# A change to a kernel

A Trainium2 kernel in raw Bass. Each change is traced through the code before it is run; then its result is given, and at the end why.

## The inputs

From the reference program:

~~~python
kernel_name = 'mk_gnn_resnorm_d4_gnn_r8_0df0b2'
~~~

The reference program's inputs, by name, type and shape:

~~~text
x: float32 [12500, 48]
src: int32 [400000]
dst: int32 [400000]
edge_attr_32: float32 [400000, 32]
edge_attr_40: float32 [400000, 40]
edge_weight: float32 [400000]
node_type_119: int32 [12500]
node_vec: float32 [12500]
L0_gnn_W1: float32 [128, 128]
L0_gnn_b1: float32 [128]
L0_gnn_W2: float32 [128, 48]
L0_gnn_b2: float32 [48]
L1_gnn_W: float32 [48, 48]
L1_gnn_b: float32 [48]
L2_gnn_W: float32 [48, 48]
L2_gnn_b: float32 [48]
L3_gnn_W1: float32 [48, 40]
L3_gnn_b1: float32 [48]
L3_gnn_W2: float32 [48, 48]
L3_gnn_b2: float32 [48]
L3_gnn_emb: float32 [119, 32]
L3_gnn_adaptW: float32 [32, 32]
L3_gnn_gamma: float32 [48]
L3_gnn_beta: float32 [48]
~~~

## The kernel

This version passes the check below. Parts that the changes do not touch are left out, as marked.

~~~python
import concourse.bass as bass
from concourse import mybir
from concourse.alu_op_type import AluOpType as ALU
from contextlib import ExitStack
import math
F32, BF16, I32, I16 = mybir.dt.float32, mybir.dt.bfloat16, mybir.dt.int32, mybir.dt.int16
ACT = mybir.ActivationFunctionType
AX = mybir.AxisListType.X
ds = bass.ds
P = 128
CT = 5
NCH = 5
GT = CT * NCH
WN = 32
GE = GT * P
CE = CT * P
F = 48
H0 = 128
EA, EB = 32, 40
NTYPE, G = 119, 32
BW = H0 + G
YW = F + G
MW = F + 1
CUTOFF = 6.0
LN_EPS = 1e-5
BANK = 512
AHEAD = 3
ROUND_BIT = 512
GROUPS = (40, 28, 20, 15, 12, 10)
# ... lines 30 to 35 stand in the diff
    def __init__(self, n, e):
        self.N, self.E = n, e
        self.NT = e // P
        self.NG = e // GE
        assert self.NG * GE == e and self.NG <= P
        self.NB = -(-n // P)
        self.NP = self.NB * P
        self.NR = self.NP // WN
        assert self.NR <= ROUND_BIT
        assert sum(GROUPS) == self.NG
        self.begin = [sum(GROUPS[:q]) for q in range(PARTS)]
        self.TAIL = -(-(GROUPS[-1] * GT + self.NB) // RT)
        self.steps = GROUPS[1:] + (self.TAIL,)
        self.step0 = [sum(self.steps[:q]) for q in range(PARTS)]
        assert all(n * GT + self.NB <= k * RT for n, k in zip(GROUPS, self.steps))
        self.NS = sum(self.steps)
        self.ZT = -(-self.NS * RT // self.NG)
        self.TT = self.ZT * self.NG
        assert P * self.TT < 1 << 24 and max(self.steps) <= P
        self.CB = max(k for k in range(1, 8) if self.NB % k == 0)
        self.NC = self.NB // self.CB
def links(eng, sem, base=0):
    count = [0]
    def link(ins):
        count[0] += 1
        ins.then_inc(sem, 1)
        eng.wait_ge(sem, base + count[0])
    return link
def bc(ap, shape):
    return ap.to_broadcast(shape)
def gnn(nc, a, out):
    pl = Plan(*a["size"])
    N, E, NT, NG, NB, NP = pl.N, pl.E, pl.NT, pl.NG, pl.NB, pl.NP
    def dram(name, shape, dt=F32):
        return nc.dram_tensor(name, shape, dt, kind="Internal").ap()
    d = dict(
        ids16=dram("ids16", [1, E], I16),
        meta=dram("meta", [NG, NCH + 1], I32),
        atab=dram("atab", [NP, H0]),
        btab=dram("btab", [NP, BW]),
        esrc=dram("esrc", [P, NT, G]),
        degs=dram("degs", [NB, P]),
        y1=dram("y1", [NP, F]),
        y2=dram("y2", [NP, YW]),
        htab=dram("htab", [NP, MW]),
        gates=dram("gates", [P, NT, F]),
        hist=dram("hist", [P, PARTS, CT * NB]),
        order=dram("order", [P * pl.TT, OW]),
        blocks=dram("blocks", [pl.NS, RT], I32),
    )
    ctx = ExitStack()
    with ctx:
        def sb(name, shape, dt=F32):
            return ctx.enter_context(nc.sbuf_tensor(name, shape, dt))
        r = dict(
            x=sb("x", [P, NB, F]),
            iota_row=sb("iota_row", [P, P]),
            iota_row_bf=sb("iota_row_bf", [P, P], BF16),
            iota_p=sb("iota_p", [P, 1]),
            ident=sb("ident", [P, P]),
            meta=sb("meta_row", [1, NG, NCH + 3], I32),
            basef=sb("basef", [P, NG + 1, NCH]),
            outdeg=sb("outdeg", [P, NB]),
            indeg=sb("indeg", [P, NB]),
            ci=sb("ci", [P, NB]),
            dis=sb("dis", [P, NB]),
            mult=sb("mult", [P, NB]),
            acc=sb("acc", [P, NP]),
            regs={}, kept={},
        )
        r["agg"] = r["acc"]
        assert 2 * NB * MW <= NP
        ps = ctx.enter_context(nc.psum_tensor("ps", [P, 8 * BANK], F32))
        with nc.sbuf_tensor("degrow", [1, NP], F32) as degrow:
            r["degrow"] = degrow
            prologue(nc, pl, a, d, r, ps)
            pass0(nc, pl, a, d, r, ps)
            epilogue0(nc, pl, a, d, r, ps)
        r["uidx"] = sb("uidx", [P, NT], I32)
        r["lof"] = sb("lof", [P, NT], BF16)
# ... lines 116 to 133 left out
    def sb(self, name, shape, dt=F32):
        return self.ctx.enter_context(self.nc.sbuf_tensor(f"{self.name}_{name}", shape, dt))
# ... lines 136 to 140 left out
def prologue(nc, pl, a, d, r, ps):
# ... lines 142 to 148 left out
    with Stage(nc, "pro") as s:
        flat = s.sb("flat", [P, NT], I32)
        flat16 = s.sb("flat16", [P, NT], I16)
        grp = s.sb("grp", [NG, GE], I32)
        lo = s.sb("lo", [NG, NCH])
        hi = s.sb("hi", [NG, NCH])
        rng = s.sb("rng", [NG, NCH], I32)
        rnd = s.sb("rnd", [NG, 2])
        out = s.sb("out", [NG, M], I32)
        row = s.sb("row", [1, NG, M], I32)
        rowf = s.sb("rowf", [1, 4, NG])
        bas = s.sb("bas", [P, NG, M], I32)
        ones = s.sb("ones", [1, NG])
        xt = s.sb("xt", [KX, 2, CN])
        zb = s.sb("zb", [NTYPE, 2, CN], I32)
# ... lines 164 to 252 left out
        def _(pe):
# ... lines 254 to 256 left out
            for c in range(NC):
# ... lines 258 to 261 left out
                for h, (first, end) in enumerate(HALVES):
                    if c:
                        pe.wait_ge(taken, (c - 1) * 2 + h + 1)
                    for j in range(first, end):
# ... lines 266 to 271 left out
        def _(act):
            copy = nc.scalar.activation
            def load(c):
                act.dma_start(zb[:, c % 2, :], a["types"][:, c * CN:(c + 1) * CN].to_broadcast([NTYPE, CN])).then_inc(z_in[c % 2], 16)
                act.dma_start(xt[0:F, c % 2, :], a["xT"][:, c * CN:(c + 1) * CN]).then_inc(xt_in[c % 2], 16)
# ... lines 277 to 282 left out
            load(0)
            load(1)
            act.wait_ge(embp, 1)
            copy(embc[:, G:2 * G], ps[0:NTYPE, 7 * BANK:7 * BANK + G], ACT.Copy).then_inc(embr, 1)
            for c in range(NC):
# ... lines 288 to 293 left out
                for h, (first, end) in enumerate(HALVES):
                    act.wait_ge(mm, c * 2 + h + 1)
                    copy(sta[:, k, first:end, :], bank[:, first:end, 0:H0], ACT.Copy)
                    copy(stb[:, k, first:end, :], bank[:, first:end, H0:H0 + BW], ACT.Copy)
                    copy(stp[:, k, first:end, :], bank[:, first:end, 2 * H0 + G:2 * H0 + 2 * G], ACT.Copy).then_inc(taken, 1)
# ... lines 299 to 302 left out
                if c + 2 < NC:
                    load(c + 2)
# ... lines 305 to 308 left out
def load_group(eng, who, pl, r, g):
    if who not in r["regs"]:
        r["regs"][who] = [eng.alloc_register(f"{who}_meta{i}") for i in range(NCH + 3)]
    regs = r["regs"][who]
    eng.load(regs, r["meta"][0:1, ds(g, 1), :])
    most = pl.NG * pl.NR
    limits = [(0, pl.NP - WN)] * NCH + [(1, pl.NR), (0, most), (0, most)]
    if who not in r["kept"]:
        r["kept"][who] = [eng.alloc_register(f"{who}_kept{i}") for i in range(2)]
    kept = r["kept"][who]
    for count, reg in zip(kept, regs[NCH + 1:]):
        eng.reg_alu(count, reg, 2 ** most.bit_length() - 1, ALU.bitwise_and)
    v = [eng.snap(reg, min_val=lo, max_val=hi) for reg, (lo, hi) in zip(regs[0:NCH + 1] + kept, limits)]
# ... lines 322 to 329 left out
def pass0(nc, pl, a, d, r, ps):
# ... lines 331 to 338 left out
    with Stage(nc, "l0") as s:
        sd = s.sb("sd", [P, GT, 2], I32)
# ... lines 341 to 353 left out
        slo = s.sb("slo", [P, GT], I32)
        shi = s.sb("shi", [P, GT], I32)
# ... lines 356 to 595 left out
def per_block(column, count):
    return bc(column.rearrange("p (b o) -> p b o", o=1), [P, count, F])
# ... lines 598 to 724 left out
def pass1(nc, pl, a, d, r, ps):
    NG, NB, TT = pl.NG, pl.NB, pl.TT
    MOST = max(pl.steps)
    assert GROUPS[0] == RT
# ... lines 729 to 738 left out
    cuts = sorted(set(pl.begin + [NB, NG]))
    segments = [(lo, hi, [q for q in range(PARTS) if pl.begin[q] <= lo][-1]) for lo, hi in zip(cuts, cuts[1:])]
    with Stage(nc, "l1") as s:
        sd = s.sb("sd", [P, GT, 2], I32)
# ... lines 743 to 746 left out
        digits = s.sb("digits", [P, 2, GT], I32)
# ... lines 748 to 751 left out
        ranki = s.sb("ranki", [P, GT], I32)
        place = s.sb("place", [P, 2, GT], I32)
# ... lines 754 to 759 left out
        tiles = s.sb("tiles", [P, PARTS, NB], I32)
# ... lines 761 to 764 left out
        tile_no = s.sb("tile_no", [P, RT])
        begun = s.sb("begun", [MOST, PARTS, NB])
        block_no = s.sb("block_no", [MOST, PARTS, RT])
        blk = s.sb("blk", [MOST, PARTS, RT], I32)
# ... lines 769 to 803 left out
        def _(sp):
# ... lines 805 to 830 left out
            for q, (step0, steps) in enumerate(zip(pl.step0, pl.steps)):
                sp.dma_start(d["blocks"][step0:step0 + steps, :], blk[0:steps, q, :]).then_inc(blk_out, 16)
# ... lines 833 to 894 left out
        def _(dve):
# ... lines 896 to 914 left out
            prep(v.memset(blk[:, :, :], 0))
            prep(v.tensor_scalar(tile_p[:, :], r["iota_p"][:, :], float(RT), None, ALU.mult))
            prep(v.tensor_scalar(tile_no[:, :], r["iota_row"][:, 0:RT], tile_p[:, :], None, ALU.add))
# ... lines 918 to 933 left out
            def group(g, part, turning):
# ... lines 935 to 976 left out
                v.tensor_scalar(r["uidx"][:, ds(g * GT, GT)], rowf[:, :], float(pl.step0[part] * RT), None, ALU.add).then_inc(self_rank, 1)
# ... lines 978 to 995 left out
            for lo, hi, part in segments:
                if lo == 0:
                    dve.wait_ge(acc_zero, 4)
                if lo == GROUPS[0]:
                    dve.wait_ge(blk_ready, GROUPS[0])
                    v.tensor_scalar(blk[:, :, :], block_no[:, :, :], float(MW), float(-MW), ALU.mult, ALU.add).then_inc(blk_ready, 1)
# ... lines 1002 to 1101 left out
            sp.dma_start(b1[:, :], a["b_1"].rearrange("(o h) -> o h", o=1).to_broadcast([P, F])).then_inc(w_in, 16)
            for c, (b, k) in enumerate(runs):
                sp.wait_ge(y_ready, c + 1)
                sp.dma_start(d["y2"][b * P:(b + k) * P, 0:F].rearrange("(b p) f -> p b f", p=P), y[:, b:b + k, :]).then_inc(y_out, 16)
            sp.wait_ge(y_out, n * 16)
        @block.tensor
        def _(pe):
            pe.wait_ge(w_in, 32)
            for c, (b, k) in enumerate(runs):
                if c >= 2:
                    pe.wait_ge(taken, c - 1)
                for j in range(k):
                    last = nc.tensor.matmul(um[c % 2][:, j, :], acc[0:F, (b + j) * P:(b + j + 1) * P], wt[:, :], start=True, stop=True)
                last.then_inc(mm, 1)
        @block.gpsimd
        def _(pool):
            for c, (b, k) in enumerate(runs):
                pool.wait_ge(normed, c + 1)
                nc.gpsimd.tensor_tensor(y[:, b:b + k, :], x[:, b:b + k, :], per_block(r["dis"][:, b:b + k], k), ALU.mult).then_inc(y_ready, 1)
        @block.scalar
        def _(act):
            act.wait_ge(deg_ready, 1)
            nc.scalar.activation(root[:, :], deg1[:, :], ACT.Sqrt).then_inc(root_ready, 1)
            act.wait_ge(eps_set, 1)
            for c in range(n + 1):
                if c < n:
                    b, k = runs[c]
                    act.wait_ge(centred, c + 1)
                    if c >= 2:
                        act.wait_ge(var_ready, c - 1)
                    nc.scalar.activation(sq[:, c % 2, 0:k, :], x[:, b:b + k, :], ACT.Square).then_inc(sq_ready, 1)
                if c:
                    b, k = runs[c - 1]
                    act.wait_ge(var_ready, c)
                    nc.scalar.activation(std[:, b:b + k], squares[:, b:b + k], ACT.Sqrt, bias=eps[:, :], scale=1.0 / F).then_inc(std_ready, 1)
        @block.vector
        def _(dve):
            v = nc.vector
            v.memset(eps[:, :], LN_EPS).then_inc(eps_set, 1)
            v.tensor_scalar(deg1[:, :], r["indeg"][:, :], 1.0, None, ALU.max).then_inc(deg_ready, 1)
            dve.wait_ge(root_ready, 1)
            v.reciprocal(cj[:, :], root[:, :]).then_inc(cj_ready, 1)
            dve.wait_ge(cj_ready, 1)
            dve.wait_ge(w_in, 32)
            def centre(c):
                b, k = runs[c]
                xs, us = x[:, b:b + k, :], u[:, c % 2, 0:k, :]
                dve.wait_ge(mm, c + 1)
                v.tensor_tensor(us, um[c % 2][:, 0:k, :], per_block(cj[:, b:b + k], k), ALU.mult).then_inc(taken, 1)
                dve.wait_ge(taken, c + 1)
                v.tensor_tensor(us, us, bc(b1[:, None, :], [P, k, F]), ALU.add).then_inc(shifted, 1)
                dve.wait_ge(shifted, c + 1)
                v.scalar_tensor_tensor(xs, us, 0.0, xs, ALU.max, ALU.add).then_inc(added, 1)
                dve.wait_ge(added, c + 1)
                v.tensor_reduce(total[:, b:b + k], xs, AX, ALU.add).then_inc(summed, 1)
                dve.wait_ge(summed, c + 1)
                v.scalar_tensor_tensor(xs, per_block(total[:, b:b + k], k), -1.0 / F, xs, ALU.mult, ALU.add).then_inc(centred, 1)
            def variance(c):
                b, k = runs[c]
                dve.wait_ge(sq_ready, c + 1)
                v.tensor_reduce(squares[:, b:b + k], sq[:, c % 2, 0:k, :], AX, ALU.add).then_inc(var_ready, 1)
            def scale(c):
                b, k = runs[c]
                xs = x[:, b:b + k, :]
                dve.wait_ge(std_ready, c + 1)
                v.reciprocal(rstd[:, b:b + k], std[:, b:b + k]).then_inc(self_v, 1)
                dve.wait_ge(self_v, c + 1)
                v.tensor_tensor(xs, xs, per_block(rstd[:, b:b + k], k), ALU.mult).then_inc(normed, 1)
            for c in range(n + 2):
                if c < n:
                    centre(c)
                if 1 <= c <= n:
                    variance(c - 1)
                if c >= 2:
                    scale(c - 2)
def pass2(nc, pl, a, d, r, ps):
    scatter_pass(nc, pl, a, d, r, ps, 2)
def pass3(nc, pl, a, d, r, ps):
    scatter_pass(nc, pl, a, d, r, ps, 3)
def load_places(eng, who, pl, r, blk, n, first, count):
# ... lines 1182 to 1188 stand in the diff
    READ0 = GROUPS[0]
    gated = layer == 3
    table = d["htab"] if gated else d["y2"]
    LW = MW if gated else YW
    SET = NCH * LW
    look = [ps[:, c * BANK:c * BANK + CT * LW].rearrange("p (t f) -> p t f", f=LW) for c in range(NCH)]
    red = [ps[:, (NCH + k) * BANK:(NCH + k) * BANK + RB[0] * MW] for k in range(2)]
    count_row = ps[:, 7 * BANK:7 * BANK + P]
    first = [sum(RB[:b]) for b in range(len(RB))]
    WIDE = NB * MW
    agg = r["agg"]
    order = d["order"].rearrange("(p t) f -> p t f", t=TT)
    LAST = len(RB) - 1
    with Stage(nc, f"l{layer}") as s:
        dstb = s.sb("dstb", [WN, 2 * GE], I16)
        msg = s.sb("msg", [P, GT, OW])
        win = s.sb("win", [WN, 2 * SET])
        oht = s.sb("oht", [WN, GE])
        nid = s.sb("nid", [WN, NCH])
# ... lines 1208 to 1214 stand in the diff
        spare = agg[:, 2 * WIDE:pl.NP].bitcast(BF16)
        parts = [spare[:, 3 * first[b] * MW:3 * (first[b] + RB[b]) * MW].rearrange("p (i k f) -> p i k f", i=3, f=MW) for b in range(len(RB))]
        hi_made, rest_made, mid_made, lo_made = (s.sem(k) for k in ("hi_made", "rest_made", "mid_made", "lo_made"))
        TAIL0 = NG - READ0
        ids_in = s.sem("ids_in")
        edge_in = s.sem("edge_in")
        sc = [s.sem(f"sc{c}") for c in range(NCH)]
        win_in = s.sem("win_in")
        win_used = s.sem("win_used")
        oht_ready = s.sem("oht_ready")
        look_ready = s.sem("look_ready")
        look_taken = s.sem("look_taken")
        look_zero = s.sem("look_zero")
        self_nid = s.sem("self_nid")
        u_ready = s.sem("u_ready")
        group_done = s.sem("group_done")
        zeros_set = s.sem("zeros_set")
        agg_zero = s.sem("agg_zero")
        count_set = s.sem("count_set")
        ord_in = [s.sem(f"ord_in{b}") for b in range(len(RB))]
        blk_in = s.sem("blk_in")
        ohs_ready, red_ready, agg_added = s.sem("ohs_ready"), s.sem("red_ready"), s.sem("agg_added")
        if gated:
            gin = s.sb("gin", [P, 2, GT, F])
            gate = s.sb("gate", [P, GT, MW])
            cwg = s.sb("cwg", [P, GT])
            cwa = s.sb("cwa", [P, GT])
            coef_ready, gate_ready = s.sem("coef_ready"), s.sem("gate_ready")
        else:
            esr = s.sb("esr", [P, 2, GT, G])
            prod = s.sb("prod", [P, GT, G])
            logit_made = s.sem("logit_made")
        block = s.block()
        @block.sync
        def _(sp):
            def load_order(n):
# ... lines 1251 to 1257 stand in the diff
                    sp.dma_start(ordb[b][:, :, :], order[:, ds(n * RT + first[b], RB[b]), :]).then_inc(ord_in[b], 16)
            def load_edges(g):
                starts, rounds, before, _last = load_group(sp, "sp", pl, r, g)
                sp.wait_ge(group_done, g + 1)
                sp.nop(nofuse=True)
                sp.dma_start(dstb[:, ds((g % 2) * GE, GE)], d["ids16"][0:1, ds(g * GE, GE)].to_broadcast([WN, GE])).then_inc(ids_in, 16)
                with sp.Fori(0, rounds) as k:
                    w = before + k
                    sp.wait_ge(win_used, w + 1)
                    sp.nop(nofuse=True)
                    for c in range(NCH):
                        sp.dma_start(win[:, ds((w % 2) * SET + c * LW, LW)], table[ds(window_at(nc, pl, starts[c], k), WN), :]).then_inc(win_in, 16)
                    sp.wait_ge(win_in, (w + 1) * 16 * NCH)
                    sp.nop(nofuse=True)
                if gated:
                    sp.dma_start(gin[:, ds(g % 2, 1), :, :].rearrange("p o t f -> p (o t f)"), d["gates"][:, ds(g * GT, GT), :].rearrange("p t f -> p (t f)")).then_inc(edge_in, 16)
                else:
                    sp.dma_start(esr[:, ds(g % 2, 1), :, :].rearrange("p o t f -> p (o t f)"), d["esrc"][:, ds(g * GT, GT), :].rearrange("p t f -> p (t f)")).then_inc(edge_in, 16)
                sp.wait_ge(ids_in, (g + 1) * 16)
                sp.wait_ge(edge_in, (g + 1) * 16)
                sp.nop(nofuse=True)
            with sp.Fori(0, READ0) as g:
                load_edges(g)
            for part in range(1, PARTS):
                begin = pl.begin[part]
                with sp.Fori(begin, begin + 1) as g:
                    load_edges(g)
                    for c in range(NCH):
                        sp.wait_ge(sc[c], begin * CT * 16 + 16)
                    load_order(g - READ0)
                with sp.Fori(begin + 1, begin + GROUPS[part]) as g:
                    load_edges(g)
                    load_order(g - READ0)
            for c in range(NCH):
                sp.wait_ge(sc[c], NG * CT * 16 + 16)
            def load_last(n):
# ... lines 1294 to 1300 stand in the diff
                    sp.wait_ge(ohs_ready, (n - 1) * len(RB) + b + 1)
                    sp.nop(nofuse=True)
                    sp.dma_start(ordb[b][:, :, :], order[:, ds(n * RT + first[b], RB[b]), :]).then_inc(ord_in[b], 16)
            with sp.Fori(TAIL0, TAIL0 + 1) as n:
                load_order(n)
            with sp.Fori(TAIL0 + 1, pl.NS) as n:
                load_last(n)
        @block.gpsimd
        def _(pool):
            pool.wait_ge(zeros_set, 1)
            for c in range(NCH):
                pool.dma_start(ordb[0][0:1, c, 0:1], zero[0:1, 0:1]).then_inc(sc[c], 16)
            pool.memset(agg[:, 0:2 * WIDE], 0.0).then_inc(agg_zero, 1)
            with pool.Fori(0, NG) as g:
                for c in range(NCH):
                    pool.wait_ge(u_ready, g * NCH + c + 1)
                    if gated:
                        pool.wait_ge(look_taken, g * NCH + c + 1)
                    pool.nop(nofuse=True)
                    for t in range(c * CT, (c + 1) * CT):
                        pool.indirect_dma_start(d["order"], bass.IndirectOffsetOnAxis(ap=uring[:, t:t + 1], axis=0),
                                                msg[:, t, :], None).then_inc(sc[c], 16)
            for c in range(NCH):
                pool.wait_ge(sc[c], NG * CT * 16 + 16)
            with pool.Fori(TAIL0, pl.NS) as n:
                m = (n - TAIL0) * len(RB)
                def less_hi(b):
                    pool.wait_ge(hi_made, m + b + 1)
                    nc.gpsimd.tensor_tensor(ordb[b][:, :, 0:MW], ordb[b][:, :, 0:MW], parts[b][:, 0, :, :], ALU.subtract).then_inc(rest_made, 1)
                def less_mid(b):
                    pool.wait_ge(mid_made, m + b + 1)
                    nc.gpsimd.tensor_tensor(parts[b][:, 2, :, :], ordb[b][:, :, 0:MW], parts[b][:, 1, :, :], ALU.subtract).then_inc(lo_made, 1)
                less_hi(0)
                for b in range(1, len(RB)):
                    less_hi(b)
                    less_mid(b - 1)
                less_mid(LAST)
        @block.vector
        def _(dve):
            v = nc.vector
            dve.sem_inc(group_done, 2)
            dve.sem_inc(self_nid, 1)
            dve.sem_inc(agg_added, RT + 2)
            dve.sem_inc(blk_in, 16)
            v.memset(zero[:, :], 0.0)
            if gated:
                v.memset(gate[:, :, :], 1.0)
            else:
                dve.sem_inc(logit_made, 1)
                v.memset(msg[:, :, :], 0.0)
            v.tensor_copy(count_row, r["iota_row"][:, :]).then_inc(count_set, 1)
            for c in range(NCH):
                link = v.memset(look[c], 0.0)
            link.then_inc(count_set, 1)
            dve.wait_ge(count_set, 2)
            dve.sem_inc(zeros_set, 1)
            def block_digits(n, b):
                lo = ordb[b][:, :, MW:OW]
                dve.wait_ge(ord_in[b], (n + 1) * 16)
                v.tensor_tensor(ohs[b][:, :, :], bc(count_row[:, None, :], [P, RB[b], P]), bc(lo, [P, RB[b], P]), ALU.is_equal).then_inc(ohs_ready, 1)
            def last_digits(n, b):
                lo = ordb[b][:, :, MW:OW]
                dve.wait_ge(ord_in[b], (n + 1) * 16)
                dve.wait_ge(red_ready, n * len(RB) + b + 1)
                v.tensor_tensor(ohsb[b][:, :, :], bc(count_row[:, None, :], [P, RB[b], P]), bc(lo, [P, RB[b], P]), ALU.is_equal).then_inc(ohs_ready, 1)
            def block_sums(n, b):
                if b == 0:
                    dve.wait_ge(blk_in, (n + 2) * 16)
                    dve.wait_ge(agg_zero, 1)
                places = load_places(dve, "place", pl, r, blk, n, first[b], RB[b])
                dve.wait_ge(red_ready, n * len(RB) + b + 1 + len(RB))
                for k in range(RB[b]):
                    nth = first[b] + k
                    dve.wait_ge(agg_added, n * RT + nth + (RT + 1 if nth else RT + 2))
                    cols = agg[:, ds(places[k] + (nth % 2) * WIDE, MW)]
                    v.tensor_tensor(cols, cols, red[b % 2][:, k * MW:(k + 1) * MW], ALU.add).then_inc(agg_added, 1)
            def group(g, reading, late, head):
                n = g - READ0
                _starts, rounds, before, last = load_group(dve, "dve", pl, r, g)
                dve.wait_ge(self_nid, before + g + 1)
# ... lines 1381 to 1446 left out
        def _(pe):
# ... lines 1448 to 1450 left out
            pe.sem_inc(red_ready, len(RB))
            pe.wait_ge(zeros_set, 1)
            def block_reduce(n, b):
                pe.wait_ge(ohs_ready, n * len(RB) + b + 1)
                pe.wait_ge(ord_in[b], (n + 1) * 16)
                pe.wait_ge(agg_added, n * RT + RT + 2 + (first[b - 1] if b >= 2 else first[b + 2] - RT if b == 0 else 0))
                for k in range(RB[b]):
# ... lines 1458 to 1460 left out
            def last_reduce(n, b):
                pe.wait_ge(ohs_ready, n * len(RB) + b + 1)
                pe.wait_ge(lo_made, (n - TAIL0) * len(RB) + b + 1)
                pe.wait_ge(agg_added, n * RT + RT + 2 + (first[b - 1] if b >= 2 else first[b + 2] - RT if b == 0 else 0))
                for k in range(RB[b]):
# ... lines 1466 to 1486 left out
            with pe.Fori(READ0, NG) as g:
                look_up(g)
                for b in range(len(RB)):
                    block_reduce(g - READ0, b)
            with pe.Fori(TAIL0, pl.NS) as n:
                for b in range(len(RB)):
                    last_reduce(n, b)
        @block.scalar
        def _(act):
# ... lines 1496 to 1525 left out
            with act.Fori(TAIL0, pl.NS) as n:
                def take_hi(b):
                    act.wait_ge(ord_in[b], (n + 1) * 16)
                    act.wait_ge(red_ready, n * len(RB) + b + 1)
                    nc.scalar.activation(parts[b][:, 0, :, :], ordb[b][:, :, 0:MW], ACT.Copy).then_inc(hi_made, 1)
                def take_mid(b):
                    act.wait_ge(rest_made, (n - TAIL0) * len(RB) + b + 1)
                    nc.scalar.activation(parts[b][:, 1, :, :], ordb[b][:, :, 0:MW], ACT.Copy).then_inc(mid_made, 1)
                take_hi(0)
                for b in range(1, len(RB)):
# ... lines 1536 to 1862 left out
~~~

## The check

Each version is built for the chip and then run in the instruction-level simulator with its race detector on. The run must end, and the outputs must be finite and agree with the reference within bounds. A version can fail by a data race, a semaphore race, a deadlock, NaN or inf, wrong values, a read of memory that it has not written, or a refusal by the build. The simulator fills memory that was never written with NaN and refuses most reads of bytes that still belong to an earlier tile. The race detector takes semaphore waits and drains, with what follows from them, as order. Queue order serves between TensorE's matmuls and transposes, except in the row-tile case below; on another engine it does not order a compute instruction's write after an earlier compute instruction's read, whatever the distance. It also counts as data races, when nothing orders them, two engines on one PSUM bank and 32-partition quadrant, reads included; two matmuls from different row tiles of one tiling mode into one bank and quadrant; and two Pool instructions in which different Q7 cores both read or both write the same 16 partitions, the cores being counted from each operand's start partition. A wait on an engine's compute instruction covers its earlier compute instructions. Most reads of SBUF or PSUM bytes last written under another tensor's name are refused, padding included.

## Change 1, to the kernel above

~~~diff
--- before.py
+++ after.py
@@ -30,6 +30,7 @@
 PARTS = len(GROUPS)
 OW = MW + 1
 RB = (10, 10, 10, 10)
+LINE = 16
 RT = sum(RB)
 RUN = 10
 class Plan:
@@ -1182,7 +1183,7 @@
     if who not in r["regs"]:
         r["regs"][who] = [eng.alloc_register(f"{who}{i}") for i in range(max(RB))]
     regs = r["regs"][who][0:count]
-    eng.load(regs, blk[0:1, ds(n % 2, 1), first:first + count])
+    eng.load(regs, blk[0:1, ds(n % 2, 1), first // count, 0:count])
     return [eng.snap(reg, min_val=0, max_val=(pl.NB - 1) * MW) for reg in regs]
 def scatter_pass(nc, pl, a, d, r, ps, layer):
     NG, NB, NT, TT = pl.NG, pl.NB, pl.NT, pl.TT
@@ -1208,7 +1209,8 @@
         uring = s.sb("uring", [P, GT], I32)
         zero = s.sb("zero", [P, 1])
         ordb = [s.sb(f"ordb{b}", [P, RB[b], OW]) for b in range(len(RB))]
-        blk = s.sb("blk", [1, 2, RT], I32)
+        assert len(set(RB)) == 1 and RB[0] <= LINE
+        blk = s.sb("blk", [1, 2, len(RB), LINE], I32)
         ohs = [s.sb(f"ohs{b}", [P, RB[b], P]) for b in range(len(RB))]
         ohsb = [ohs[b][:, 0:RB[b] // 2, :].bitcast(BF16).rearrange("p k (j n) -> p (k j) n", n=P) for b in range(len(RB))]
         assert all(k % 2 == 0 for k in RB) and 2 * (pl.NP - 2 * WIDE) >= 3 * RT * MW
@@ -1251,7 +1253,7 @@
                 sp.wait_ge(agg_added, n * RT + 2)
                 sp.wait_ge(blk_in, (n + 1) * 16)
                 sp.nop(nofuse=True)
-                sp.dma_start(blk[:, ds(n % 2, 1), :].rearrange("q s k -> q (s k)"), d["blocks"][ds(n, 1), :]).then_inc(blk_in, 16)
+                sp.dma_start(blk[:, ds(n % 2, 1), :, 0:RB[0]].rearrange("q s b k -> (q s) b k"), d["blocks"][ds(n, 1), :].rearrange("o (b k) -> o b k", k=RB[0])).then_inc(blk_in, 16)
                 for b in range(len(RB)):
                     sp.wait_ge(red_ready, n * len(RB) + b + 1)
                     sp.nop(nofuse=True)
@@ -1294,7 +1296,7 @@
                 sp.wait_ge(agg_added, n * RT + 2)
                 sp.wait_ge(blk_in, (n + 1) * 16)
                 sp.nop(nofuse=True)
-                sp.dma_start(blk[:, ds(n % 2, 1), :].rearrange("q s k -> q (s k)"), d["blocks"][ds(n, 1), :]).then_inc(blk_in, 16)
+                sp.dma_start(blk[:, ds(n % 2, 1), :, 0:RB[0]].rearrange("q s b k -> (q s) b k"), d["blocks"][ds(n, 1), :].rearrange("o (b k) -> o b k", k=RB[0])).then_inc(blk_in, 16)
                 for b in range(len(RB)):
                     sp.wait_ge(lo_made, (n - (TAIL0 + 1)) * len(RB) + b + 1)
                     sp.nop(nofuse=True)
~~~

### Trace

1. Hunks in order.
- Constants: `LINE = 16` is added; `RB = (10, 10, 10, 10)`, so RT = 40.
- `load_places`: the register load now reads `blk[0:1, ds(n % 2, 1), first // count, 0:count]`, where it read `first:first + count` of a row of RT.
- Tile: `blk` goes from `[1, 2, 40]` to `[1, 2, 4, 16]` I32, with an assert on RB.
- `load_order`: the DMA writes `blk[:, ds(n % 2, 1), :, 0:10]` as `(q s) b k` from `d["blocks"]` row n as `o b k`; semaphore `blk_in`, +16.
- `load_last`: the same DMA.

2. Names. `blk` in `scatter_pass` is a stage tensor, distinct from `pass1`'s `blk` of shape `[MOST, PARTS, RT]`, which still writes `d["blocks"]` as `[steps, RT]`. `LINE` is module level and defined before use. The assert: set(RB) = {10}, length 1, 10 <= 16. It holds.

3. Indices of the read. Calls are `load_places(dve, "place", pl, r, blk, n, first[b], RB[b])`, with first = 0, 10, 20, 30 and count = 10. `first // count` = 0, 1, 2, 3. Block b of the row, elements 10b..10b+9, is written to `[slot, b, 0:10]` by the DMA. For b = 2 the old read was 20:30; the new one is line 2, columns 0:10, holding source 20..29. The values agree. Registers: max(RB) = 10, regs[0:10]; the load gives 10 words.

4. Shape of the load's pattern. `blk[0:1, ds(n % 2, 1), first // count, 0:count]` mixes a dynamic slice, an integer index and a static slice. The integer drops a dimension: [1, 1, 10]. The old pattern was also [1, 1, 10], and `eng.load(regs, r["meta"][0:1, ds(g, 1), :])` has that form too. Integer indices after a `ds` do not occur elsewhere in the printed lines, but integers and dynamic slices each do: `ordb[0][0:1, c, 0:1]`, and `gin[:, ds(g % 2, 1), :, :]`. The static offset is 16b, added to the dynamic 64·(n % 2). Both slots lie within 128 elements.

5. Shape of the DMA. Destination `blk[:, ds(n % 2, 1), :, 0:10]` is [1, 1, 4, 10], steps 64 for s, 16 for b, 1 for k. The rearrange `q s b k -> (q s) b k` merges q (count 1) and s (count 1). Could the merge be refused? The old line was `q s k -> q (s k)`, merging s with a contiguous k. Here q has the partition step of one row, 128 elements, and s has 64 with count 1: 128 is not 64·1 by stride. A merge of (q s) needs step(q) = step(s)·count(s) in a strict rule: 64·1 = 64 against 128. With both counts 1 the step has no effect, so a rule that drops size-1 dims accepts. A printed analogue is `gin[:, ds(g % 2, 1), :, :].rearrange("p o t f -> p (o t f)")`: there o has count 1 and step GT·F, contiguous with t, so it passes the strict rule also. The partition merge is different in kind: it puts s into dim 0.

6. What dim 0 becomes. If the merge takes s's step, dim 0 has step 64 and count 1, rather than the row step 128. The Trainium skill's SBUF page says compute engines need dim 0 to step exactly one row; the statement is about compute operands, and its DMA page says the DGE takes the partition from dim 0. With count 1 no step is ever taken, so the start address decides: partition 0, offset 64·(n % 2). The bytes written would be right. Whether the builder accepts the merge is not shown; nothing printed refuses it.

7. Source. `d["blocks"][ds(n, 1), :]` is [1, 40]; `o (b k) -> o b k` with k = 10 gives [1, 4, 10]. The destination is [1, 4, 10]. Sizes match. Each run is 10 words, 40 bytes, last dim contiguous; both sides I32, so no cast on the sync queue.

8. Ordering. The increment stays 16 for one DMA. n = 0: `sp.wait_ge(blk_in, 16)` is met by `dve.sem_inc(blk_in, 16)`; DVE waits `(n + 2) * 16` = 32. n = 1 waits 32, DVE 48. Slot reuse: n = 2 writes slot 0 after `agg_added` >= n·RT + 2 = 82. DVE's initial 42 plus 40 adds of step 0 gives 82, so every place of step 0 was loaded before those adds. Closed, unchanged by the layout.

9. Unwritten bytes. Columns 10..15 of each line are never written. The load reads 0:10 only; a whole-line read appears nowhere in the printed code. Other uses of `blk` in `scatter_pass`'s omitted lines are not visible. Does a race arise by strided extent? DVE reads slot n % 2 while SP writes the other slot; slots are 64 words apart, disjoint, and the same-slot case is ordered by step 8.

10. Space: 128·4 = 512 bytes against 320, an extra 192 per partition. Growth is small.

11. Weighing. Addresses, counts and semaphores all agree. The riskiest access is the DMA destination with `(q s) b k`; its single-count dims make any address identical, and the reuse is closed by `sp.wait_ge(agg_added, n * RT + 2)`. The remaining doubt is a build refusal at the merge or at the mixed index. The forecast is a pass.

Verdict before the run: it passes the check (chance of passing: 80 in 100).

### Result

The version was refused by the build.

~~~text
AssertionError: Cannot rearrange SBTensorHandle or PSumTensorHandle across different partitions
  line 1179, in pass2: scatter_pass(nc, pl, a, d, r, ps, 2)
  line 1250, in scatter_pass: @block.sync
  line 1289, in _: load_order(g - READ0)
  line 1256, in load_order: sp.dma_start(blk[:, ds(n % 2, 1), :, 0:RB[0]].rearrange("q s b k -> (q s) b k"), d["blocks"][ds(n, 1), :].rearrange("o (b k) -> o b k", k=RB[0])).then_inc(blk_in, 16)
~~~

## Trying a fix

Step 5 found it: `(q s)` puts `s` into dim 0, which the message refuses as a rearrange across partitions. Line 1256 in `load_order` is the first hit; `load_last` holds the same slip. A repair must keep `q` alone; `q (s b) k` gives [1, 4, 10].

~~~diff
--- before.py
+++ after.py
@@ -1254,5 +1254,5 @@
                 sp.wait_ge(blk_in, (n + 1) * 16)
                 sp.nop(nofuse=True)
-                sp.dma_start(blk[:, ds(n % 2, 1), :, 0:RB[0]].rearrange("q s b k -> (q s) b k"), d["blocks"][ds(n, 1), :].rearrange("o (b k) -> o b k", k=RB[0])).then_inc(blk_in, 16)
+                sp.dma_start(blk[:, ds(n % 2, 1), :, 0:RB[0]].rearrange("q s b k -> q (s b) k"), d["blocks"][ds(n, 1), :].rearrange("o (b k) -> o b k", k=RB[0])).then_inc(blk_in, 16)
                 for b in range(len(RB)):
                     sp.wait_ge(red_ready, n * len(RB) + b + 1)
@@ -1297,5 +1297,5 @@
                 sp.wait_ge(blk_in, (n + 1) * 16)
                 sp.nop(nofuse=True)
-                sp.dma_start(blk[:, ds(n % 2, 1), :, 0:RB[0]].rearrange("q s b k -> (q s) b k"), d["blocks"][ds(n, 1), :].rearrange("o (b k) -> o b k", k=RB[0])).then_inc(blk_in, 16)
+                sp.dma_start(blk[:, ds(n % 2, 1), :, 0:RB[0]].rearrange("q s b k -> q (s b) k"), d["blocks"][ds(n, 1), :].rearrange("o (b k) -> o b k", k=RB[0])).then_inc(blk_in, 16)
                 for b in range(len(RB)):
                     sp.wait_ge(lo_made, (n - (TAIL0 + 1)) * len(RB) + b + 1)
~~~

The partition dimension now stays alone, and `s` with step 64 equals four lines of step 16, so `(s b)` merges even by a strict rule. Both sides are [1, 4, 10], and the waits and the increment of 16 are unchanged. The remaining risk is a fault that the refusal hid: the integer index after `ds` in `load_places`, or the 192 extra bytes per partition. Both look small, so a pass is likely. Chance of passing: 85 in 100.

The patched version passed the check.

The patched version passed the check; it was not run on a chip. The patch cures the fault and gives up nothing: `LINE`, the waits and the increment of 16 stay. The run tested both hunks together, neither alone, and it took the integer index in `load_places` and the extra 192 bytes as well. "Step 5 found it" says too much: step 5 asked "Could the merge be refused?" and left it open.

## Why change 1 failed

The rule that decides the case is the builder's, known from its message: in raw Bass, a rearrange of an SBUF or PSUM tensor (`SBTensorHandle` or `PSumTensorHandle`) may not group the partition dim with a free dim, and counts of 1 do not exempt it. The Trainium skill's SBUF page points the same way: every dim after dim 0 steps along the partition. Before the change, `rearrange("q s k -> q (s k)")` kept `q` alone in front and merged free dims only.

On a chip. The build refuses this version, so no program exists and nothing reaches a chip.

The trace in hindsight. Step 5 stood at the right place. It noted that the merge "puts s into dim 0", unlike the `gin` line, whose `p` stays alone. But it treated the matter as one of strides and let "a rule that drops size-1 dims accepts" stand beside the strict rule, under which 128 differs from 64 and the merge fails. Step 6 went on to the address that would be written and closed with "nothing printed refuses it", which took the absence of a printed rule as leave.

The removed line and both `"p o t f -> p (o t f)"` views keep the partition letter alone on the right, and dim 0 has a separate role. That was a reason to give a refusal more weight, though no printed line stated the rule. Step 11 named this line as the riskiest and still called a pass. The counts of steps 3, 7 and 8 hold, and the patched version's pass agrees with them.

To carry over. When a change rearranges a view of an SBUF or PSUM tensor, check that the partition letter stands alone as the first dim on the right of the rearrange; the builder refused a group that joined it to a free dim even though both had count 1.
